# A change to a kernel

A Trainium2 kernel in raw Bass. Each change is traced through the code before it is run; then its result is given, and at the end why.

## The inputs

The reference program's inputs, by name, type and shape:

~~~text
x: float32 [4, 32, 128, 128]
L0_conv_norm1_w: float32 [1]
L0_conv_norm1_b: float32 [1]
L0_conv_Kcw: float32 [1, 32, 32, 17, 2]
L0_conv_Ksw: float32 [32, 1]
L0_conv_Qcw: float32 [1, 32, 32, 17, 2]
L0_conv_Qsw: float32 [32, 1]
L0_conv_Vcw: float32 [1, 32, 32, 17, 2]
L0_conv_Vsw: float32 [32, 1]
L0_conv_Pcw: float32 [32, 1, 64, 33, 2]
L0_conv_Psw: float32 [1, 32]
L0_conv_attn_w: float32 [1]
L0_conv_attn_b: float32 [1]
L0_conv_norm2_w: float32 [1]
L0_conv_norm2_b: float32 [1]
L0_conv_m0cw: float32 [1, 1, 64, 33, 2]
L0_conv_m0sw: float32 [1, 1]
L0_conv_m1cw: float32 [1, 1, 64, 33, 2]
L0_conv_m1sw: float32 [1, 1]
L0_conv_mon_w: float32 [1]
L0_conv_mon_b: float32 [1]
L1_attn_Wq: float32 [128, 128]
L1_attn_Wk: float32 [128, 128]
L1_attn_Wv: float32 [128, 128]
L1_ffn_gate_w: float32 [64, 128]
L1_ffn_gate_b: float32 [64]
L1_ffn_weight1: float32 [64, 129, 512]
L1_ffn_weight2: float32 [64, 513, 128]
~~~

## The kernel

This version passes the check below. Parts that the changes do not touch are left out, as marked.

~~~python
import numpy as np
import concourse.bass as bass
from concourse import mybir
from collections import defaultdict
from contextlib import ExitStack
F32 = mybir.dt.float32
F16 = mybir.dt.float16
BF16 = mybir.dt.bfloat16
ALU = mybir.AluOpType
ACT = mybir.ActivationFunctionType
AX = mybir.AxisListType
B, T, H, W = 4, 32, 128, 128
N = B * T
NH = 32
KY, KX = 64, 33
M = KY * KX
LK, LX = 32, 17
ML = LK * LX
NLC = -(-ML // 128)
NR = 6
MR = M // NR
NQ = 8
NEB = 5
ROW_BANKS = (0, 2, 3)
MADE = {"e": 1, "c": 2, "g8": 3, "rc": 4, "rim": 5, "xl": 6, "xs": 7,
        "xe": 8, "ct": 9, "sd": 10, "p": 11, "pb": 12, "pbt": 13, "mt": 14, "pbar": 15}
ONCE = {"ct": 1, "g8": 2, "is": 3, "xlt": 4, "gram": 5, "pt": 6, "mix0": 7, "mix1": 8, "fold": 9, "gram1": 10, "var1": 11, "gram2": 12, "var2": 13}
GW, GE = 4, 16384
EPS = 1e-5
TOK = H * T
NT = T
D = W
EX, HID, TOPK = 64, 512, 8
EG = 4
NEG = -1e30
SCALE = float(D) ** -0.5
QUP, KUP = 16.0, 1024.0
UB = 72
CHUNK_COLUMNS = 1152
LIFT = 8.0
AUP = 64.0
def first_unit(g):
    return g * (g + 1)
def attention_plan():
    chunks, first, last = defaultdict(list), {}, {}
    s = left = UB * B
    for b in reversed(range(B)):
        for g in reversed(range(8)):
            due = UB * b + first_unit(g) - 3
            if s > due:
                s, left = due, CHUNK_COLUMNS
            last[b, g] = s
            for k in reversed(range(g + 1)):
                for t in reversed(range(4)):
                    w = 512 if k < g else 128 * (t + 1)
                    if w > left:
                        s, left = s - 1, CHUNK_COLUMNS + 512 * (s <= 12)
                    chunks[s].insert(0, (b, g, t, k))
                    left -= w
            first[b, g] = s
    want, jobs, made = [], {}, {}
    for b in range(B):
        for a in range(4):
            ready = UB * (b - 1) + 14 + 6 * a if b else first[0, 0] - 7 + 3 * a
            for i in range(2):
                want.append((first[b, 2 * a] - 2, ready, ("kt", b, a, i), None))
            for n in (2 * a, 2 * a + 1):
                want.append((first[b, n] - 1, ready, ("qp", b, n, 0), ("kt", b, a, 1)))
        for g in range(8):
            want.append((UB * b + first_unit(g) - 2, last[b, g] + 1, ("m", b, g, 0), ("qp", b, g, 0)))
            for h in range(2):
                want.append((UB * b + first_unit(g + 2), UB * b + first_unit(g + 1) + 2, ("out", b, g, h), None))
    s = min(w[1] for w in want)
    while want:
        able = [w for w in want if w[1] <= s and (w[3] is None or w[3] in made)]
        if able:
            job = min(able)
            want.remove(job)
            jobs[s] = job[2]
            made[job[2]] = s
            assert s <= job[0], (s, job)
        s += 1
    return jobs, chunks
CONST_LAYOUT = [("ident", 128), ("ones", 128), ("group", 128), ("mask", 128), ("fh", 66), ("fwr", 132), ("fwi", 132),
                ("ih", 128), ("iw", 128)]
# ... lines 86 to 108 left out
    def __init__(self, eng, sem):
        self.eng, self.sem, self.base, self.n = eng, sem, 0, 0
    def later(self, ins):
        self.n += 1
        ins.then_inc(self.sem, 1)
        self.eng.wait_ge(self.sem, self.base + self.n)
def conv_attn_hybrid(nc, io, out):
    with ExitStack() as ctx:
        def sb(name, shape):
            return ctx.enter_context(nc.sbuf_tensor(name, shape, F32))
        sems = {}
        def sem(name):
            if name not in sems:
                sems[name] = ctx.enter_context(nc.semaphore(name))
            return sems[name]
        CW = sum(w for _, w in CONST_LAYOUT)
        U = sb("U", [128, N, W])
        V = sb("V", [128, 128 * 128])
        A = sb("A", [128, 2 * KX, N])
        Z = sb("Z", [128, 3, M])
        DB = sb("DB", [128, 3, 512])
        CST = sb("CST", [128, CW])
        ST = sb("ST", [128, N, 6])
        MI = sb("MI", [128, 2128])
        PS = ctx.enter_context(nc.psum_tensor("PS", [128, 8, 512], F32))
        e_dram = nc.dram_tensor("e_planes", (NR, NH, 3, MR), F32, kind="Internal").ap()
        x_dram = nc.dram_tensor("x_planes", (NR, N, 3, MR), F32, kind="Internal").ap()
# ... lines 136 to 147 left out
        def mi(width):
            at[0] += width
            assert at[0] <= 2128
            return MI[:, at[0] - width:at[0]]
        CT = mi(3 * NLC * NH).rearrange("p (c k n) -> p c k n", c=3, k=NLC)
# ... lines 153 to 155 left out
        PAR = {n: par[:, i:i + 1] for i, n in enumerate(
# ... lines 157 to 167 left out
        WS = mi(8 * 128).rearrange("p (k n) -> p k n", k=8)
        XN = Uf[:, 0:3072].rearrange("p (c i w) -> p c i w", c=3, i=8)
        XQ = Uf[:, 3072:5120].rearrange("p (c i w) -> p c i w", c=2, i=8)
        XE = Uf[:, 0:2 * M].rearrange("p (c m) -> p c m", c=2)
        XEk = Uf[:, 0:2 * M].rearrange("p (c k x) -> p c k x", c=2, x=KX)
        XL = Uf[:, 4224:5312].rearrange("p (c m) -> p c m", c=2)
        XET = Uf[:, 5376:9600].rearrange("p (k n) -> p k n", n=N)
        XLT = Uf[:, 9600:11520].rearrange("p (c k n) -> p c k n", c=3, k=NLC)
        ZP = [Uf[:, o:o + 2048].rearrange("p (n s) -> p n s", n=16) for o in (0, 2048, 5376, 7424)]
        SD = Uf[:, 12928:13952].rearrange("p (n s) -> p n s", n=NH)
        SE = Uf[:, 13952:14976].rearrange("p (n s) -> p n s", n=NH)
        PT = Uf[:, 8448:9472].rearrange("p (g s) -> p g s", g=NQ)
        EB = Uf[:, 9600:9600 + 3 * MR * NEB].rearrange("p (c k m) -> p c k m", c=NEB, k=3)
        YB = Uf[:, 0:8448].rearrange("p (c b k m) -> p c b k m", c=2, b=B, k=3)
        XR = Af.rearrange("p (c b k m) -> p c b k m", c=2, b=B, k=3)
        SG = Uf[:, 10880:12928].rearrange("p (k n) -> p k n", n=128)
        SG2 = SG[:, 0, :]
        WR = MI[:, 0:4 * KX].rearrange("p (l x c) -> p l x c", l=2, c=2)
        WN = MI[:, 4 * KX:6 * KX].rearrange("p (l x) -> p l x", l=2)
        wrow = MI[0:1, 624:880].rearrange("p (l k c) -> p l k c", l=2, c=2)
        AM = Af.rearrange("p (c x n) -> p c x n", c=2, n=N)
        dc_part, image_var, image_rstd, image_diag = WS[:, 2, :], WS[:, 3, :], WS[:, 6, :], WS[:, 7, :]
        MV = WS[:, 0:2, :].rearrange("p k n -> p (k n)")
        root_args = [rc[:, 0:4], istat[:, 2:3], WS[:, 3, :], WS[:, 5, :], image_var, image_var, WS[:, 3, :]]
        XS = Af[:, 0:M]
        WP = V[0:NH, 0:2 * M].rearrange("p (k x c) -> p k x c", k=KY, c=2)
        QKV = V[0:NH, 4224:7488].rearrange("p (w k x c) -> p w k x c", w=3, k=LK, c=2)
        P3 = V[0:NH, 7488:13824].rearrange("p (k m) -> p k m", k=3)
        CR = V[0:NH, 13824:14368]
        CI = V[0:NH, 14368:14912]
# ... lines 198 to 204 left out
        KHL, QHL, XHL = ([[sets[6 * p + 2 * c + i][0][:, sets[6 * p + 2 * c + i][1]:sets[6 * p + 2 * c + i][1] + 2048].bitcast(F16)
                           for i in range(2)] for p in range(2)] for c in range(3))
        XHL = [[x.rearrange("p (t d) -> p t d", d=D) for x in pair] for pair in XHL]
        ident16, mask16 = (WS[:, 4, 64 * i:64 * i + 64].bitcast(BF16) for i in range(2))
        identh = WS[:, 5, 0:64].bitcast(F16)
        AF = [Af, Z[:].rearrange("p c m -> p (c m)")]
        PSf = PS[:].rearrange("p b w -> p (b w)")
        EX32 = [AF[1][:, 1024 * i:1024 * i + 1024] for i in range(2)]
        EHI = [AF[1][:, 2048 + 512 * i:2560 + 512 * i].bitcast(F16) for i in range(3)]
        ELO = [DB[:, i, :].bitcast(F16) for i in range(3)]
        OTS = CST[:, 512:1024]
        OTM = [AF[1][:, 5744 + 260 * i:6004 + 260 * i].rearrange("p (j d) -> p j d", j=2) for i in range(2)]
        AHL = [AF[1][:, 4096 + 64 * i:4160 + 64 * i].bitcast(F16) for i in range(2)]
        WV = AF[1][:, 4224:4354]
# ... lines 219 to 230 left out
        gwn = AF[1][0:EX, 5216:5344]
        gbs = AF[1][:, 5344:5345]
        top8 = AF[1][:, 5352:5360]
        stf = ST[:].rearrange("p n k -> p (n k)")
        poolT = stf[:, 0:EX * B + 28]
        b2n = AF[1][:, 5616:5744]
        outE = AF[1][:, 5744:6256].rearrange("p (q b o) -> p q b o", q=2, b=2)
        NF2, NTR, NIM = 11, 17, 32
        BY_DVE = {g for g in range(NTR) if g % 8 == 7}
        def rows_by(layer, k):
            by = lambda l, i: "i1_dve" if i % 5 in ((1, 3) if l == 1 else (2,)) else "i1_sc"
            mine = by(layer, k)
            return mine, sum(by(l, i) == mine for l in range(1, layer + 1) for i in range(NIM if l < layer else k + 1))
        NU = UB * B
        jobs, chunks = attention_plan()
        slots = range(min(jobs), max(jobs) + 4)
        row = [jobs[s] for s in slots if s in jobs]
        turn = {j: n for n, j in enumerate(row)}
        chunk_no = {c: n for n, c in enumerate(c for s in slots for c in chunks[s])}
        kind_no = {j: sum(i[0] == j[0] for i in row[:n]) for n, j in enumerate(row)}
        group_no = {(b, g): 8 * b + g for b in range(B) for g in range(8)}
        units = [(b, g, j) for b in range(B) for g in range(8) for j in range(2 * g + 2)]
        def key_tiles(u):
            b, g, j = units[u]
            at, out = 0, []
            for k in (2 * j, 2 * j + 1):
                q = 128 * max(0, k - 4 * g)
                out.append((k, q, at, 512 - q))
                at += 512 - q
            return out
        def width(u):
            return sum(w for _, _, _, w in key_tiles(u))
        def prep_slot(b, c):
            return UB * (b - 1) + 3 + 3 * c if b else slots.start + 3 * (c // 2)
        def stage(b, c):
            return Af[:, 512 * c:512 * c + 512] if b == 0 else AF[1][:, 3584:4096]
        XTS = [DB[:, 0, :], DB[:, 1, :], DB[:, 2, :], stf[:, 0:512]]
        LG = [Af[:, 0:TOK], Af[:, TOK:2 * TOK]]
        LR = [AF[1][:, 0:TOK], V[:, 3 * TOK:4 * TOK]]
        MN = AF[1][:, 0:TOK].rearrange("p (t e) -> p t e", e=2 * EX)
        VG = V[:].rearrange("p (c k x) -> p c k x", c=4, k=2)
        W1B = VG[:, :, 0, :].rearrange("p c (e h) -> p c e h", e=EG)
        W2B = VG[:, :, 1, :].rearrange("p c (e k o) -> p c e k o", e=EG, k=4)
        B1T = MI[:, 0:EX * 4].rearrange("p (e k) -> p e k", k=4)
        HB = WS[:, 2, :].rearrange("p (c x) -> p c x", c=2)
        HG = [WS[:, 3, 0:96], WS[:, 6, 0:96]]
        OT = WS[:, 4:6, :].rearrange("p k n -> p (k n)").rearrange("p (b e) -> p b e", b=B)
        HP = [DB[:, 0, :], DB[:, 1, :]]
        RB = [DB[:, 2, 0:D], DB[:, 2, D:2 * D]]
        NG = EX // EG
        def sync_l1(sp):
            sp.wait_ge(sem("l1_start"), 1)
            sp.dma_start(B1T, io["L1_ffn_weight1"][:, D, :].rearrange("e (p k) -> p e k", k=4)).then_inc(sem("b1_in"), 16)
            sp.wait_ge(sem("pv_mm"), NU)
            for g in range(NG):
                if g == 3:
                    sp.wait_ge(sem("gate_ready"), 2)
                if g >= 4:
                    sp.wait_ge(sem("e2_mm"), g - 3)
                e = slice(EG * g, EG * g + EG)
                sp.dma_start(W1B[:, g % 4], io["L1_ffn_weight1"][e, 0:D, :].rearrange("e d h -> d e h")).then_inc(sem(f"ew_in{g % 4}"), 16)
                sp.dma_start(W2B[:, g % 4].rearrange("p e k o -> p e (k o)"),
                             io["L1_ffn_weight2"][e, 0:HID, :].rearrange("e (p k) o -> p e (k o)", k=4)).then_inc(sem(f"ew_in{g % 4}"), 16)
            for s in range(8):
                sp.wait_ge(sem("fin_ready"), 4 * s + 4)
                for b in range(2 * (s // 4), 2 * (s // 4) + 2):
                    i = T * b + 8 * (s % 4)
                    sp.dma_start(out_nat[:, i:i + 8, :], U[:, i:i + 8, :]).then_inc(sem("out_done"), 16)
            sp.wait_ge(sem("out_done"), 16 * 4 * B)
        def tensor_l1(pe):
            pe.wait_ge(sem("l1w_in"), 16 * 8)
            pe.wait_ge(sem("fold_ready"), 1)
            pe.matmul(PS[:, 1, 0:128], WN3[:, 0, :], WN3[:, 1, :], start=True, stop=True)
            pe.transpose(PS[:, 1, 128:256], WN3[:, 2, :], ident)
            pe.transpose(PS[:, 1, 384:384 + EX], gwn, ident[0:EX, 0:EX]).then_inc(sem("wt_mm"), 1)
            pe.wait_ge(sem("wt_ready"), 1)
            def spare_bank(job):
                n = turn[job]
                if n:
                    before = row[n - 1]
                    done = {"kt": "kt_ev", "qp": "ql_ev", "m": "ml_ev", "out": "os_ev"}[before[0]]
                    pe.wait_ge(sem(done), kind_no[before] + 1)
            def turn_tokens(job):
                _, b, a, i = job
                pe.wait_ge(sem("tl_ready"), 8 * b + 2 * a + 2)
                for t in range(8):
                    mm = pe.transpose(PS[:, 7, :].bitcast(F16)[:, 128 * t:128 * t + 128], XHL[b % 2][i][:, 8 * a + t, :], identh)
                mm.then_inc(sem("kt_mm"), 1)
            def project(job):
                _, b, n, _ = job
                t = slice(512 * n, 512 * n + 512)
                pe.wait_ge(sem("kt_ev"), 8 * b + 2 * (n // 2) + 2)
                pe.matmul(PS[:, 7, :], AHL[0], KHL[b % 2][0][:, t], start=True, stop=False)
                pe.matmul(PS[:, 7, :], AHL[0], KHL[b % 2][1][:, t], start=False, stop=False)
                pe.matmul(PS[:, 7, :], AHL[1], KHL[b % 2][0][:, t], start=False, stop=True).then_inc(sem("qp_mm"), 1)
            def turn_maxima(job):
                _, b, g, _ = job
                pe.wait_ge(sem("mr_ready"), group_no[b, g] + 1)
                for t in range(4):
                    mm = pe.matmul(PS[0:1, 7, 128 * t:128 * t + 128], mr[:, g % 2, t:t + 1], ident, start=True, stop=True)
                mm.then_inc(sem("m_mm"), 1)
            def weigh_out(job):
                _, b, g, h = job
                pe.wait_ge(sem("sums_ev"), group_no[b, g] + 1)
                for j in range(2):
                    mm = pe.matmul(PS[:, 7, 256 * j:256 * j + 130], OTS[:, 256 * h + 128 * j:256 * h + 128 * j + 128], WV, start=True, stop=True)
                mm.then_inc(sem("out_mm"), 1)
            def top_scores(c):
                b, g, t, k = c
                pe.wait_ge(sem("ql_ev"), 8 * b + g + 1)
                if chunk_no[c] >= 2:
                    pe.wait_ge(sem("ch_ev"), chunk_no[c] - 1)
                n, o = 4 * g + t, PS[:, 4 + chunk_no[c] % 2, :]
                q, keys = QHL[b % 2][0][:, 128 * n:128 * n + 128], KHL[b % 2][0]
                if k < g:
                    mm = pe.matmul(o, q, keys[:, 512 * k:512 * k + 512], start=True, stop=True)
                else:
                    w = 128 * t + 128
# ... lines 349 to 351 left out
            def scores(u, i):
                b, g, j = units[u]
                if i == 0:
                    pe.wait_ge(sem("ml_ev"), group_no[b, g] + 1)
                    if u >= 2:
                        pe.wait_ge(sem("hi_ev"), u - 1)
# ... lines 358 to 366 left out
                if i:
                    mm.then_inc(sem("st_mm"), 1)
            def weigh(u, i):
                b, g, j = units[u]
# ... lines 371 to 383 left out
            for s in slots:
                left = list(chunks[s])
                behind = {1: (1,), 2: (0, 2), 3: (0, 2, 3)}.get(len(left), (0, 1, 2, 3))
                for i in range(4):
                    if i < 2 and 0 <= s < NU:
                        scores(s, i)
                    if i >= 2 and 0 <= s - 2 < NU:
                        weigh(s - 2, i - 2)
                    if left and i in behind:
                        top_scores(left.pop(0))
                for c in left:
                    top_scores(c)
                if s in jobs:
                    job = jobs[s]
                    spare_bank(job)
                    if job[0] == "kt":
                        turn_tokens(job)
                    elif job[0] == "qp":
                        project(job)
                    elif job[0] == "m":
                        turn_maxima(job)
                    else:
                        weigh_out(job)
            def gate_bank(n):
                if n >= 4:
                    pe.wait_ge(sem(f"g_ev{n % 2}"), (n - 4) // 2 + 1)
            def logits(c):
                for h in range(2):
                    pe.wait_ge(sem(f"g_ev{h}"), c + 1)
                if c >= 2:
                    pe.wait_ge(sem("lg_ev"), c - 1)
                for h in range(2):
                    mm = pe.matmul(PS[64 * h:64 * h + 64, 4 + c % 2, :], gwT, XTS[(2 * c + h) % 4], start=True, stop=True)
                mm.then_inc(sem("lg_mm"), 1)
            for c in range(16):
# ... lines 419 to 443 left out
            def hidden(g):
                pe.wait_ge(sem(f"ew_in{g % 4}"), 32 * (g // 4 + 1))
                if g >= 2:
                    pe.wait_ge(sem("hp_ready"), g - 1)
                for e in range(EG):
                    mm = pe.matmul(PS[32 * e:32 * e + 32, g % 2, :], poolT[:, B * (EG * g + e):B * (EG * g + e) + 32], W1B[:, g % 4, e, :], start=True, stop=True)
                mm.then_inc(sem("e1_mm"), 1)
            def turn_hidden(g):
                pe.wait_ge(sem("hp_ready"), g + 1)
                if g >= 2:
                    pe.wait_ge(sem("h_ev"), g - 1)
                for k in range(4):
                    mm = pe.transpose(PS[:, 2 + g % 2, 128 * k:128 * k + 128], HP[g % 2][:, k:HID:4], ident)
                mm.then_inc(sem("ht_mm"), 1)
            def result(g):
                pe.wait_ge(sem("hg_ready"), g + 1)
                if g >= 2:
                    pe.wait_ge(sem("rb_ready"), g - 1)
                for k in range(4):
                    for e in range(EG):
                        mm = pe.matmul(PS[32 * e:32 * e + 32, 4 + g % 2, 0:D], HG[g % 2][:, 16 * e + 4 * k:16 * e + 4 * k + 32],
                                       W2B[:, g % 4, e, k, :], start=(k == 0), stop=(k == 3))
                mm.then_inc(sem("e2_mm"), 1)
            def turn_result(g):
                pe.wait_ge(sem("rb_ready"), g + 1)
                if g >= 2:
                    pe.wait_ge(sem("ot_ev"), g - 1)
                pe.transpose(PS[:, 6 + g % 2, 0:128], RB[g % 2], ident).then_inc(sem("rt_mm"), 1)
# ... lines 472 to 493 left out
        def pool_l1(pool, pool_steps):
            pool.wait_ge(sem("norm_ready"), 1)
            def normalize(b, c):
                x = stage(b, c).rearrange("p (t d) -> p t d", d=D)
                if b:
                    pool.wait_ge(sem("tl_ready"), 8 * b + c)
                    pool.wait_ge(sem("pv_mm"), UB * (b - 1))
                for t in range(4):
                    n = NT * b + 4 * c + t
                    ins = pool.tensor_scalar(x[:, t, :], U[:, n, :], tka[:, n:n + 1], tkb[:, n:n + 1], ALU.mult, ALU.add)
                pool_steps.later(ins)
                pool_steps.later(pool.memset(x[:, :, 0:1], 32.0 * KUP))
                pool.tensor_copy(XHL[b % 2][0][:, 4 * c:4 * c + 4, :], x).then_inc(sem("xh_pool"), 1)
            def add_out(job):
                _, b, g, h = job
                n = kind_no[job]
                pool.wait_ge(sem("os_ev"), n + 1)
                pool.wait_ge(sem("rd_ready"), n + 1)
                x = OTM[n % 2][:, :, 0:128]
                for j in range(2):
                    ins = pool.tensor_scalar(x[:, j], x[:, j], rd[:, n % 2, j:j + 1], None, ALU.mult)
                pool_steps.later(ins)
                u = U[:, NT * b + 4 * g + 2 * h:NT * b + 4 * g + 2 * h + 2, :]
                pool.tensor_tensor(u, u, x, ALU.add).then_inc(sem("or_ready"), 1)
# ... lines 518 to 524 left out
        def scalar_l1(act):
            def root8():
                act.wait_ge(sem("var_ready"), 8 + root8.n)
                act.activation(WS[:, 1, :], WS[:, 3, :], ACT.Sqrt).then_inc(sem("root_ready"), 1)
                root8.n += 1
            root8.n = 0
            root8()
            def cast_high(c):
                act.wait_ge(sem("xn_dve"), c // 2 + 1)
                act.activation(XHL[0][0][:, 4 * c:4 * c + 4, :], stage(0, c).rearrange("p (t d) -> p t d", d=D), ACT.Copy).then_inc(sem("xh_act"), 1)
            def exponentials(u):
                w = width(u)
                s = PSf[:, 1024 * (u % 2):1024 * (u % 2) + w]
                act.wait_ge(sem("st_mm"), u + 1)
                if u >= 2:
                    act.wait_ge(sem("lo_ev"), u - 1)
                act.activation(EX32[u % 2][:, 0:w], s, ACT.Exp, scale=SCALE / (QUP * KUP), bias=pb).then_inc(sem("ex_ev"), 1)
                if u >= 3:
                    act.wait_ge(sem("pv_mm"), u - 2)
                act.activation(EHI[u % 3][:, 0:w], s, ACT.Exp, scale=SCALE / (QUP * KUP), bias=pb).then_inc(sem("hi_ev"), 1)
            def take_sums(u):
                b, g, j = units[u]
                act.wait_ge(sem("pv_mm"), u + 1)
                if group_no[b, g]:
                    act.wait_ge(sem("out_mm"), 2 * group_no[b, g])
                act.activation(OTS, PS[:, 6, :], ACT.Copy).then_inc(sem("sums_ev"), 1)
            cast_high(0)
            for s in slots:
                if 0 <= s < NU:
                    exponentials(s)
                if 0 <= s - 2 < NU and units[s - 2][2] == 2 * units[s - 2][1] + 1:
                    take_sums(s - 2)
                if s in jobs:
                    kind, b, x, y = job = jobs[s]
                    if kind == "kt":
                        act.wait_ge(sem("kt_mm"), kind_no[job] + 1)
                        act.activation(KHL[b % 2][y][:, 1024 * x:1024 * x + 1024], PS[:, 7, :].bitcast(F16), ACT.Copy).then_inc(sem("kt_ev"), 1)
                    elif kind == "qp":
                        act.wait_ge(sem("qp_mm"), kind_no[job] + 1)
                        act.activation(QHL[b % 2][0][:, 512 * x:512 * x + 512], PS[:, 7, :], ACT.Copy, scale=QUP / (AUP * KUP)).then_inc(sem("qh_ev"), 1)
                    elif kind == "m":
                        act.wait_ge(sem("m_mm"), kind_no[job] + 1)
                        act.activation(QHL[b % 2][0][0:1, 512 * x:512 * x + 512], PS[0:1, 7, :], ACT.Copy, scale=-1.0 / (32.0 * KUP)).then_inc(sem("mh_ev"), 1)
                    else:
                        n = kind_no[job]
                        act.wait_ge(sem("out_mm"), n + 1)
                        if n >= 2:
                            act.wait_ge(sem("or_ready"), n - 1)
                        act.activation(OTM[n % 2], PS[:, 7, :].rearrange("p (j d) -> p j d", j=2)[:, :, 0:130], ACT.Copy).then_inc(sem("os_ev"), 1)
                for c in range(2, 8, 2):
                    if prep_slot(0, c) == s:
                        cast_high(c)
            root8()
            act.wait_ge(sem("coef_ready"), 1)
            def norm_chunk(c):
                i = NT * (2 * (c // 8) + 1) + 4 * (c % 8)
                for j in range(i, i + 4):
                    ins = act.activation(U[:, j, :], U[:, j, :], ACT.Identity, scale=tkr[:, j:j + 1], bias=tkn[:, j:j + 1])
                ins.then_inc(sem("xn_ready1"), 1)
            def gate_exp(q):
                act.wait_ge(sem("gm_ready"), q + 1)
                act.activation(LG[q], LG[q], ACT.Exp, bias=gmx[:, q, 0:1], accum_out=gmx[:, q, 1:2]).then_inc(sem("gexp_ready"), 1)
            norm_chunk(0)
            for c in range(16):
# ... lines 589 to 591 left out
                if c >= 2:
                    act.wait_ge(sem("lg_mm"), c - 1)
                act.activation(XTS[(2 * c + 1) % 4], PS[:, (2 * c + 1) % 4, :], ACT.Copy).then_inc(sem("g_ev1"), 1)
                if c == 9:
                    gate_exp(0)
            gate_exp(1)
            for q in range(2):
                for g in range(1, 8, 2):
                    act.wait_ge(sem("g_mm"), 32 + 8 * q + g + 1)
                    if q:
                        act.wait_ge(sem("pool_mm"), 1)
                    act.activation(AF[1][:, 512 * g:512 * g + 512], PS[:, g % 4, :], ACT.Copy).then_inc(sem("g_ev1"), 1)
            for s in range(NG + 1):
                if s < NG:
                    act.wait_ge(sem("e1_mm"), s + 1)
                    if s >= 2:
                        act.wait_ge(sem("ht_mm"), s - 1)
                    act.activation(HP[s % 2], PS[:, s % 2, :], ACT.Copy).then_inc(sem("hp_ready"), 1)
                if s >= 1:
                    g = s - 1
# ... lines 612 to 632 left out
        def vector_l1(dve, st, image_stats, row_moments):
            later = st.later
            def token_norm(ready):
                row_moments()
                m, e, v = WS[:, 0, :], WS[:, 1, :], WS[:, 3, :]
                later(dve.tensor_tensor(v, m, m, ALU.mult))
                later(dve.tensor_tensor(v, e, v, ALU.subtract))
                dve.tensor_scalar(v, v, EPS, None, ALU.add).then_inc(sem("var_ready"), 1)
                dve.wait_ge(sem("root_ready"), ready)
                later(dve.reciprocal(tkr, e))
                later(dve.scalar_tensor_tensor(tkn, m, -1.0, tkr, ALU.mult, ALU.mult))
# ... lines 644 to 650 left out
            def normalize(b, c):
                x = stage(b, c).rearrange("p (t d) -> p t d", d=D)
                for t in range(4):
                    n = NT * b + 4 * c + t
                    ins = dve.tensor_scalar(x[:, t, :], U[:, n, :], tka[:, n:n + 1], tkb[:, n:n + 1], ALU.mult, ALU.add)
                later(ins)
                dve.memset(x[:, :, 0:1], 32.0 * KUP).then_inc(sem("xn_dve"), 1)
            def split_low(b, c):
                n = 8 * b + c
                if b or c % 2:
                    dve.wait_ge(sem("xh_pool"), 4 + 8 * (b - 1) + c + 1 if b else c // 2 + 1)
                else:
                    dve.wait_ge(sem("xh_act"), c // 2 + 1)
                x = stage(b, c).rearrange("p (t d) -> p t d", d=D)
                hi, lo = (y[:, 4 * c:4 * c + 4, :] for y in XHL[b % 2])
                dve.tensor_tensor(lo, x, hi, ALU.subtract).then_inc(sem("tl_ready"), 1)
            def take_top(c):
                b, g, t, k = c
                dve.wait_ge(sem("ch_mm"), chunk_no[c] + 1)
                if t == k == 0 and group_no[b, g] >= 2:
                    dve.wait_ge(sem("mr_ready"), group_no[b, g] - 1)
                w = 512 if k < g else 128 * t + 128
                dve.tensor_reduce(bm[:, g % 2, t, k:k + 1], PS[:, 4 + chunk_no[c] % 2, 0:w], AX.X, ALU.max).then_inc(sem("ch_ev"), 1)
                if t == 3 and k == g:
                    dve.wait_ge(sem("ch_ev"), chunk_no[c] + 1)
                    if group_no[b, g] >= 2:
                        dve.wait_ge(sem("m_mm"), group_no[b, g] - 1)
                    dve.tensor_reduce(mr[:, g % 2, :], bm[:, g % 2, :, 0:g + 1], AX.X, ALU.max).then_inc(sem("mr_ready"), 1)
            def low_halves(u):
                w = width(u)
                dve.wait_ge(sem("ex_ev"), u + 1)
                dve.wait_ge(sem("hi_ev"), u + 1)
                if u >= 3:
                    dve.wait_ge(sem("pv_mm"), u - 2)
                dve.tensor_tensor(ELO[u % 3][:, 0:w], EX32[u % 2][:, 0:w], EHI[u % 3][:, 0:w], ALU.subtract).then_inc(sem("lo_ev"), 1)
            def finish_job(job):
                kind, b, x, y = job
                t = slice(512 * x, 512 * x + 512)
                if kind == "qp":
                    dve.wait_ge(sem("qh_ev"), kind_no[job] + 1)
                    dve.scalar_tensor_tensor(QHL[b % 2][1][:, t], PS[:, 7, :], QUP / (AUP * KUP), QHL[b % 2][0][:, t], ALU.mult, ALU.subtract).then_inc(sem("ql_ev"), 1)
                elif kind == "m":
                    dve.wait_ge(sem("mh_ev"), kind_no[job] + 1)
                    dve.scalar_tensor_tensor(QHL[b % 2][1][0:1, t], PS[0:1, 7, :], -1.0 / (32.0 * KUP), QHL[b % 2][0][0:1, t], ALU.mult, ALU.subtract).then_inc(sem("ml_ev"), 1)
                elif kind == "out":
                    n = kind_no[job]
                    dve.wait_ge(sem("os_ev"), n + 1)
                    dve.reciprocal(rd[:, n % 2, :], OTM[n % 2][:, :, 128]).then_inc(sem("rd_ready"), 1)
            def out_stats(job):
                _, b, g, h = job
                dve.wait_ge(sem("or_ready"), kind_no[job] + 1)
                for n in range(NT * b + 4 * g + 2 * h, NT * b + 4 * g + 2 * h + 2):
                    ins = dve.bn_stats(ST[:, n, :], U[:, n, :])
                return ins
# ... lines 705 to 726 left out
            def norm_chunk(c):
                i = NT * 2 * (c // 8) + 4 * (c % 8)
                for j in range(i, i + 4):
                    ins = dve.tensor_scalar(U[:, j, :], U[:, j, :], tkr[:, j:j + 1], tkn[:, j:j + 1], ALU.mult, ALU.add)
                ins.then_inc(sem("xn_ready0"), 1)
            def take_logits(c):
                dve.wait_ge(sem("lg_mm"), c + 1)
                dve.tensor_scalar(LG[c // 8][:, 512 * (c % 8):512 * (c % 8) + 512], PS[:, 4 + c % 2, :], gbs, -3e38, ALU.add, ALU.max,
                                  accum_out=bmax[:, c:c + 1]).then_inc(sem("lg_ev"), 1)
                if c % 8 == 7:
                    q = c // 8
                    dve.wait_ge(sem("lg_ev"), c + 1)
                    later(dve.tensor_reduce(gmx[:, q, 0:1], bmax[:, 8 * q:8 * q + 8], AX.X, ALU.max))
                    dve.tensor_scalar(gmx[:, q, 0:1], gmx[:, q, 0:1], -1.0, None, ALU.mult).then_inc(sem("gm_ready"), 1)
            def pooled(q):
                return dve.tensor_copy(poolT[:, 0:EX * B].rearrange("p (e b) -> p e b", b=B)[:, :, 2 * q:2 * q + 2],
                                       PS[:, 6, 128 * q:128 * q + 128].rearrange("p (b e) -> p e b", b=2))
# ... lines 744 to 774 left out
            def take_hidden(g):
                dve.wait_ge(sem("ht_mm"), g + 1)
                if g >= 2:
                    dve.wait_ge(sem("hg_ready"), g - 1)
                dve.tensor_tensor(HB[:, g % 2, :].rearrange("p (e k b) -> p e k b", e=EG, k=4),
                                  PS[:, 2 + g % 2, :].rearrange("p (k e r b) -> p r e k b", k=4, e=EG, b=B)[:, 0],
                                  B1T[:, EG * g:EG * g + EG, :].unsqueeze(3).broadcast_to([128, EG, 4, B]), ALU.add).then_inc(sem("h_ev"), 1)
            def take_result(g):
                dve.wait_ge(sem("e2_mm"), g + 1)
                if g >= 2:
                    dve.wait_ge(sem("rt_mm"), g - 1)
                dve.tensor_copy(RB[g % 2], PS[:, 4 + g % 2, 0:D]).then_inc(sem("rb_ready"), 1)
            def place_result(g):
                dve.wait_ge(sem("rt_mm"), g + 1)
                dve.tensor_copy(OT[:, :, EG * g:EG * g + EG], PS[:, 6 + g % 2, 0:128].rearrange("p (e r b) -> p r b e", e=EG, b=B)[:, 0]).then_inc(sem("ot_ev"), 1)
# ... lines 790 to 812 left out
        def value_products(eng, k):
            r = k // NQ
            eng.wait_ge(sem(f"e_in{k % NEB}"), 64 * (k // NEB + 1))
            if k % NQ == 0:
                eng.wait_ge(sem(f"xr_modes{r % 2}"), 64 * (r // 2 + 1))
            if k >= 2:
                eng.wait_ge(sem("v_mm"), k - 1)
            eng.tensor_tensor(YB[:, k % 2].rearrange("p b k m -> p b (k m)"), XR[:, r % 2].rearrange("p b k m -> p b (k m)"),
                              EB[:, k % NEB].rearrange("p k m -> p (k m)").unsqueeze(1).broadcast_to([128, B, 3 * MR]),
                              ALU.mult).then_inc(sem("y_dve"), 1)
        def score_products(eng, z):
            h, k = z // (3 * NLC), z // 3 % NLC
            xc, wc = ((2, 0), (1, 1), (0, 2))[z % 3]
            w = min(128, ML - 128 * k)
            if z >= 4:
                eng.wait_ge(sem("s_mm"), z - 3)
            eng.tensor_tensor(ZP[z % 4][0:w], XLT[0:w, xc, k, :].unsqueeze(1).broadcast_to([w, 16, N]),
                              CT[0:w, wc, k, 16 * h:16 * h + 16].unsqueeze(2).broadcast_to([w, 16, N]),
                              ALU.mult).then_inc(sem("zp_dve"), 1)
        def emptied(eng, what, g, rounds=0, groups=0):
            eng.wait_ge(sem(f"{what}{g % 2}"), rounds * ((groups + 1 - g % 2) // 2) + g // 2 + 1)
        def all_emptied(eng, what, rounds, groups):
            eng.wait_ge(sem(f"{what}0"), rounds * ((groups + 1) // 2))
            eng.wait_ge(sem(f"{what}1"), rounds * (groups // 2))
        def forward_evacs(eng, layer, mmsem, scale):
            odd = eng.engine == nc.scalar.engine
            for g in range(int(odd), NF2, 2):
                eng.wait_ge(sem(mmsem), max(layer - 1, 0) * NF2 + g + 1)
                n = 3 if g < NF2 - 1 else 2
                j0 = 1 if g == 0 else 0
# ... lines 843 to 888 left out
            def load_modes(r, n):
                if r >= 2:
                    sp.wait_ge(sem("y_dve"), NQ * (r - 1))
                sp.dma_start(XR[32 * n:32 * n + 32, r % 2].rearrange("p b k m -> p b (k m)"), x_dram[r].rearrange("(b s) k m -> s b (k m)", b=B)
                             ).then_inc(sem(f"xr_modes{r % 2}"), 16)
# ... lines 894 to 952 left out
        def _(pe):
            pe.wait_ge(sem("consts_in"), 16)
            def half_forward(layer, k, src, bank_evac):
                if k >= 4:
                    pe.wait_ge(sem(bank_evac), k - 3 + 32 * layer)
                for j in range(4):
                    mm = pe.matmul(PS[:, k % 4, 66 * j:66 * j + 128], src(j), fh_wide, start=True, stop=True)
                mm.then_inc(sem("f1_mm"), 1)
            def forward(layer, mmsem):
                pe.wait_ge(sem("a_ready"), layer + 1)
                for g in range(NF2):
                    if g >= 4:
                        emptied(pe, "f2_ev", g - 4, layer, NF2)
                    for j in range(3):
                        ky = 3 * g + j
                        o = PS[:, g % 4, 132 * j:132 * j + 132]
                        pe.matmul(o, A[:, ky, :], cst["fwr"], start=True, stop=False)
                        mm = pe.matmul(o, A[:, KX + ky, :], cst["fwi"], start=False, stop=True)
                    mm.then_inc(sem(mmsem), 1)
            def weighted_modes(layer):
                pe.wait_ge(sem("z_ready"), layer + 1)
                def squares(g):
                    pe.wait_ge(sem("am_ev"), NTR * (layer - 1) + g + 1)
                    for x in range(2 * g, min(2 * g + 2, KX)):
                        mm = pe.matmul(PS[:, 4, 0:128], AM[:, 0, x, :], AM[:, 0, x, :] if x else dc_part, start=x == 0, stop=x == KX - 1)
                    return mm
# ... lines 979 to 991 left out
                pe.wait_ge(sem("dg_ready"), layer)
                pe.matmul(PS[:, 6, 0:128], ones, image_diag, start=True, stop=True).then_inc(sem("once_mm"), 1)
            def plain_modes(layer):
                pe.wait_ge(sem("z_ready"), layer + 1)
                for g in range(NTR):
                    if g >= 4:
                        emptied(pe, "tr_ev", g - 4, layer, NTR)
                    for i in range(4 * g, min(4 * g + 4, 2 * KX)):
                        c, kx = divmod(i, KX)
                        mm = pe.matmul(PS[:, g % 4, 128 * (i % 4):128 * (i % 4) + 128], Zk[:, c:c + 2, :, kx], ident,
                                       is_transpose=True, start=True, stop=True)
                    mm.then_inc(sem("tr_mm"), 1)
                all_emptied(pe, "tr_ev", layer + 1, NTR)
            def inverse(layer):
# ... lines 1006 to 1009 left out
                def rows_out(k):
                    if layer:
                        done, n = rows_by(layer, k)
                        pe.wait_ge(sem(done), n)
                    else:
                        pe.wait_ge(sem("i1_ev"), k + 1)
                def rows(k):
                    if k >= 3:
                        rows_out(k - 3)
                    for j in range(4):
                        mm = pe.matmul(PS[0:66, ROW_BANKS[k % 3], 128 * j:128 * j + 128], A_modes[:, :, 4 * k + j], cst["ih"],
                                       start=True, stop=True)
                    mm.then_inc(sem("i1_mm"), 1)
                def columns(k):
                    rows_out(k)
                    if k >= 4:
                        pe.wait_ge(sem("i2_ev"), 32 * layer + k - 3)
                    for j in range(4):
                        mm = pe.matmul(PS[:, 4 + k % 4, 128 * j:128 * j + 128], DB[0:66, k % 3, 128 * j:128 * j + 128],
                                       cst["iw"][0:66, :], start=True, stop=True)
                    mm.then_inc(sem("i2_mm"), 1)
# ... lines 1031 to 1051 left out
            pe.wait_ge(sem("once_dve"), MADE["g8"])
            pe.matmul(PS[:, 6, 0:8], cst["group"], G8, start=True, stop=True).then_inc(sem("once_mm"), 1)
            pe.wait_ge(sem("once_dve"), MADE["rc"])
            pe.matmul(PS[:, 6, 16:17], SG[:, 4, :], ones[:, 0:1], start=True, stop=True)
# ... lines 1056 to 1095 left out
            pe.wait_ge(sem("once_dve"), MADE["pbt"])
            pe.matmul(PS[:, 7, 0:1], Pbt, beta, start=True, stop=True).then_inc(sem("once_mm"), 1)
            pe.wait_ge(sem("pt_ev"), 2)
            for k in range(NR * NQ):
# ... lines 1100 to 1129 left out
            pe.wait_ge(sem("i2_ev"), 32)
            pe.matmul(PS[:, 7, 0:256], ones, MV, start=True, stop=True).then_inc(sem("mv_mm"), 1)
            for layer in (1, 2):
                for k in range(32):
# ... lines 1134 to 1140 left out
            pe.wait_ge(sem("mv_ready"), 2)
            pe.matmul(PS[:, 0, 0:256], ones, MV, start=True, stop=True).then_inc(sem("mv_mm"), 1)
            tensor_l1(pe)
        @block.scalar
        def _(act):
            st = Steps(act, sem("act_step"))
            def root():
                root.n += 1
                act.wait_ge(sem("var_ready"), root.n)
                v = root_args[root.n - 1]
                act.activation(v, v, ACT.Sqrt).then_inc(sem("root_ready"), 1)
            root.n = 0
            for c in range(16):
# ... lines 1154 to 1157 left out
                for k in range(2 * c, 2 * c + 2):
                    act.wait_ge(sem("f1_mm"), k + 1)
                    act.activation(A[:, :, 4 * k:4 * k + 4].rearrange("p k n -> p n k"), PS[:, k % 4, 0:264].rearrange("p (n k) -> p n k", n=4), ACT.Copy).then_inc(sem("f1_ev"), 1)
            root()
            root()
            act.wait_ge(sem("alpha_ready"), 1)
            forward_evacs(act, 0, "f2_mm_x", alpha)
            act.wait_ge(sem("x_beta"), 1)
            act.activation(XE, Z[:, 0:2, :], ACT.Copy, scale=float(np.sqrt(2.0))).then_inc(sem("xe_scaled"), 1)
            for g in range(9):
                act.wait_ge(sem("xet_mm"), g + 1)
                w = 512 if g < 8 else 128
                act.activation(Uf[:, 5376 + 512 * g:5376 + 512 * g + w], PS[:, g % 3, 0:w], ACT.Copy).then_inc(sem("xet_ev"), 1)
            act.wait_ge(sem("once_dve"), MADE["rim"])
            act.wait_ge(sem("xi_in"), 64)
# ... lines 1173 to 1179 left out
            for h in range(2):
                act.activation(PT[:, 4 * h:4 * h + 4, :].rearrange("p n s -> p (n s)"), PS[:, 2 + h, :], ACT.Copy).then_inc(sem("pt_ev"), 1)
            act.wait_ge(sem("x_out"), 48)
            for r in range(NR):
                act.wait_ge(sem("v_mm"), NQ * (r + 1))
                act.activation(Z[:, 2, MR * r:MR * r + MR], PS[:, 3 * (r % 2), 0:MR], ACT.Copy).then_inc(sem("k1_ready"), 1)
            Um = U[:].rearrange("p n w -> p w n")
            for g in range(1, 32, 2):
                act.wait_ge(sem("mx_mm"), g + 1)
                act.activation(Um[:, 4 * g:4 * g + 4, :], PS[:, g % 4, :].rearrange("p (w n) -> p w n", w=4), ACT.Copy).then_inc(sem("mx_ev1"), 1)
            def weigh_modes(layer):
                for g in range(NTR):
                    if g not in BY_DVE:
                        act.wait_ge(sem("tr_mm"), layer * NTR + g + 1)
                        for x in range(2 * g, min(2 * g + 2, KX)):
                            ins = act.activation(AM[:, :, x, :], PS[:, g % 4, 256 * (x % 2):256 * (x % 2) + 256].rearrange("p (c n) -> p c n", c=2),
                                                 ACT.Copy, scale=WR[:, layer - 1, x, 0:1])
                        ins.then_inc(sem("am_act"), 1)
            def inverse_evacs(layer):
                for g in range(1, NTR, 2) if layer == 0 else ():
                    act.wait_ge(sem("tr_mm"), layer * NTR + g + 1)
                    act.activation(Af[:, 512 * g:512 * (g + 1)], PS[:, g % 4, :], ACT.Copy).then_inc(sem("tr_ev1"), 1)
                if layer:
                    weigh_modes(layer)
                    root()
                    act.wait_ge(sem("rs_ready"), layer)
                for k in range(NIM):
# ... lines 1207 to 1216 left out
                    else:
                        act.activation(DB[0:66, k % 3, :], PS[0:66, ROW_BANKS[k % 3], :], ACT.Copy).then_inc(sem("i1_ev"), 1)
                    if layer == 1:
                        if k >= 2:
# ... lines 1221 to 1224 left out
            def gelu(k):
                act.wait_ge(sem("y1_ready"), k + 1)
                v = Vn[:, 4 * k:4 * k + 4, :]
                act.activation(v, v, ACT.Gelu).then_inc(sem("src_ready"), 1)
# ... lines 1229 to 1300 left out
            def half_evac(layer, k):
                dve.wait_ge(sem("f1_mm"), 32 * layer + k + 1)
                dve.tensor_copy(A[:, :, 4 * k:4 * k + 4].rearrange("p k n -> p n k"), PS[:, k % 4, 0:264].rearrange("p (n k) -> p n k", n=4)).then_inc(sem("f1_ev"), 1)
# ... lines 1304 to 1414 left out
            def value_sums(r):
                m = slice(MR * r, MR * r + MR)
                dve.wait_ge(sem("k1_ready"), r + 1)
                if r == 0:
                    dve.wait_ge(sem("x_out"), 48)
                dve.tensor_tensor(Z[:, 0, m], Z[:, 2, m], PS[:, 3 * (r % 2) + 2, 0:MR], ALU.subtract)
                later(dve.tensor_tensor(Z[:, 1, m], Z[:, 2, m], PS[:, 3 * (r % 2) + 1, 0:MR], ALU.add))
                dve.tensor_scalar(Z[:, 2, m], Z[:, 0, m], -1.0, None, ALU.mult).then_inc(sem("zv_ev"), 1)
# ... lines 1423 to 1439 left out
            def transposed_evacs(layer):
                for g in range(0, NTR, 2):
                    dve.wait_ge(sem("tr_mm"), layer * NTR + g + 1)
                    w = 512 if g < NTR - 1 else 256
                    dve.tensor_copy(Af[:, 512 * g:512 * g + w], PS[:, g % 4, 0:w]).then_inc(sem("tr_ev0"), 1)
            def image_stats(src, k):
                for j in range(4):
                    ins = dve.bn_stats(ST[:, 4 * k + j, :], src[:, 4 * k + j, :])
                return ins
            def row_moments():
                s = ST[:].rearrange("p n k -> p k n")
                t, m, e = WS[:, 2, :], WS[:, 0, :], WS[:, 1, :]
                later(dve.tensor_tensor(m, s[:, 1], s[:, 4], ALU.add))
                later(dve.tensor_scalar(m, m, 0.5, None, ALU.mult))
                later(dve.tensor_tensor(e, s[:, 2], s[:, 5], ALU.add))
                later(dve.tensor_scalar(e, e, 1.0 / 128, None, ALU.mult))
                for i in (1, 4):
                    later(dve.scalar_tensor_tensor(t, s[:, i], 0.5, s[:, i], ALU.mult, ALU.mult))
                    later(dve.tensor_tensor(e, e, t, ALU.add))
# ... lines 1459 to 1584 left out
_INS = ['x', 'L0_conv_norm1_w', 'L0_conv_norm1_b', 'L0_conv_Kcw', 'L0_conv_Ksw', 'L0_conv_Qcw', 'L0_conv_Qsw', 'L0_conv_Vcw',
# ... lines 1586 to 1588 left out
def kernel(**inputs):
# ... lines 1590 to 1594 left out
    for name in _INS:
        a = _np.ascontiguousarray(inputs[name])
        arrays[f"in_{name}"] = a
        io[name] = nc.dram_tensor(f"in_{name}", a.shape, mybir.dt.from_np(a.dtype), kind="ExternalInput").ap()
    c = shape_constants()
    arrays["in_consts"] = c
    io["consts"] = nc.dram_tensor("in_consts", c.shape, F32, kind="ExternalInput").ap()
    out = nc.dram_tensor("out_0", (B, T, H, W), F32, kind="ExternalOutput").ap()
# ... lines 1603 to 1606 left out
~~~

## The check

Each version is built for the chip and then run in the instruction-level simulator with its race detector on. The run must end, and the outputs must be finite and agree with the reference within bounds. A version can fail by a data race, a semaphore race, a deadlock, NaN or inf, wrong values, a read of memory that it has not written, or a refusal by the build. The simulator fills memory that was never written with NaN and refuses most reads of bytes that still belong to an earlier tile. The race detector takes semaphore waits and drains, with what follows from them, as order. Queue order serves between TensorE's matmuls and transposes, except in the row-tile case below; on another engine it does not order a compute instruction's write after an earlier compute instruction's read, whatever the distance. It also counts as data races, when nothing orders them, two engines on one PSUM bank and 32-partition quadrant, reads included; two matmuls from different row tiles of one tiling mode into one bank and quadrant; and two Pool instructions in which different Q7 cores both read or both write the same 16 partitions, the cores being counted from each operand's start partition. A wait on an engine's compute instruction covers its earlier compute instructions. Most reads of SBUF or PSUM bytes last written under another tensor's name are refused, padding included.

## Change 1, to the kernel above

~~~diff
--- before.py
+++ after.py
@@ -61,11 +61,9 @@
     want, jobs, made = [], {}, {}
     for b in range(B):
         for a in range(4):
-            ready = UB * (b - 1) + 14 + 6 * a if b else first[0, 0] - 7 + 3 * a
-            for i in range(2):
-                want.append((first[b, 2 * a] - 2, ready, ("kt", b, a, i), None))
+            ready = UB * (b - 1) + 14 + 6 * a if b else first[0, 0] - 5 + 3 * a
             for n in (2 * a, 2 * a + 1):
-                want.append((first[b, n] - 1, ready, ("qp", b, n, 0), ("kt", b, a, 1)))
+                want.append((first[b, n] - 1, ready, ("qp", b, n, 0), None))
         for g in range(8):
             want.append((UB * b + first_unit(g) - 2, last[b, g] + 1, ("m", b, g, 0), ("qp", b, g, 0)))
             for h in range(2):
@@ -281,6 +279,18 @@
         def sync_l1(sp):
             sp.wait_ge(sem("l1_start"), 1)
             sp.dma_start(B1T, io["L1_ffn_weight1"][:, D, :].rearrange("e (p k) -> p e k", k=4)).then_inc(sem("b1_in"), 16)
+            for b in range(B):
+                for a in range(4):
+                    if b >= 2 and a == 0:
+                        sp.wait_ge(sem("st_mm"), UB * (b - 1))
+                    for i in range(2):
+                        if b == i == 0:
+                            sp.wait_ge(sem("xh_act"), a + 1)
+                            sp.wait_ge(sem("xh_pool"), a + 1)
+                        else:
+                            sp.wait_ge(sem("tl_ready"), 8 * b + 2 * a + 2)
+                        sp.dma_start(KHL[b % 2][i][:, 1024 * a:1024 * a + 1024].rearrange("p (t q) -> p t q", q=128),
+                                     XHL[b % 2][i][:, 8 * a:8 * a + 8, :].rearrange("p t d -> p (t d)"), transpose=True).then_inc(sem(f"kt_in{a}"), 16)
             sp.wait_ge(sem("pv_mm"), NU)
             for g in range(NG):
                 if g == 3:
@@ -308,18 +318,12 @@
                 n = turn[job]
                 if n:
                     before = row[n - 1]
-                    done = {"kt": "kt_ev", "qp": "ql_ev", "m": "ml_ev", "out": "os_ev"}[before[0]]
+                    done = {"qp": "ql_ev", "m": "ml_ev", "out": "os_ev"}[before[0]]
                     pe.wait_ge(sem(done), kind_no[before] + 1)
-            def turn_tokens(job):
-                _, b, a, i = job
-                pe.wait_ge(sem("tl_ready"), 8 * b + 2 * a + 2)
-                for t in range(8):
-                    mm = pe.transpose(PS[:, 7, :].bitcast(F16)[:, 128 * t:128 * t + 128], XHL[b % 2][i][:, 8 * a + t, :], identh)
-                mm.then_inc(sem("kt_mm"), 1)
             def project(job):
                 _, b, n, _ = job
                 t = slice(512 * n, 512 * n + 512)
-                pe.wait_ge(sem("kt_ev"), 8 * b + 2 * (n // 2) + 2)
+                pe.wait_ge(sem(f"kt_in{n // 2}"), 32 * (b + 1))
                 pe.matmul(PS[:, 7, :], AHL[0], KHL[b % 2][0][:, t], start=True, stop=False)
                 pe.matmul(PS[:, 7, :], AHL[0], KHL[b % 2][1][:, t], start=False, stop=False)
                 pe.matmul(PS[:, 7, :], AHL[1], KHL[b % 2][0][:, t], start=False, stop=True).then_inc(sem("qp_mm"), 1)
@@ -396,9 +400,7 @@
                 if s in jobs:
                     job = jobs[s]
                     spare_bank(job)
-                    if job[0] == "kt":
-                        turn_tokens(job)
-                    elif job[0] == "qp":
+                    if job[0] == "qp":
                         project(job)
                     elif job[0] == "m":
                         turn_maxima(job)
@@ -556,10 +558,7 @@
                     take_sums(s - 2)
                 if s in jobs:
                     kind, b, x, y = job = jobs[s]
-                    if kind == "kt":
-                        act.wait_ge(sem("kt_mm"), kind_no[job] + 1)
-                        act.activation(KHL[b % 2][y][:, 1024 * x:1024 * x + 1024], PS[:, 7, :].bitcast(F16), ACT.Copy).then_inc(sem("kt_ev"), 1)
-                    elif kind == "qp":
+                    if kind == "qp":
                         act.wait_ge(sem("qp_mm"), kind_no[job] + 1)
                         act.activation(QHL[b % 2][0][:, 512 * x:512 * x + 512], PS[:, 7, :], ACT.Copy, scale=QUP / (AUP * KUP)).then_inc(sem("qh_ev"), 1)
                     elif kind == "m":
~~~

### Trace

1. The diff, hunk by hunk.
 - `attention_plan`: the `("kt", ...)` jobs go, the batch-0 `ready` moves from `first[0, 0] - 7 + 3 * a` to `first[0, 0] - 5 + 3 * a`, and `qp` loses its prerequisite.
 - `sync_l1`: 32 transposing DMAs from `XHL[b % 2][i]` to `KHL[b % 2][i]`, 1024 f16 columns each, incrementing `kt_in{a}`; waits on `st_mm`, `xh_act`, `xh_pool`, `tl_ready`.
 - `spare_bank`, `turn_tokens`, `project`: the PE transposes into bank 7 go; `project` waits `kt_in{n // 2}` for `32 * (b + 1)`.
 - PE dispatch: the `kt` arm goes.
 - `scalar_l1`: the `kt` evacuation and `kt_ev` go.

2. Layout. The removed code placed `XHL[i][:, 8a+t, :]` transposed at columns `1024a + 128t`. The DMA views the destination as `p (t q)` and the source as `p (t d)`, so d lands on partitions and q in block t: the same placement if the DMA transposes the whole 128 by 1024 operand. The data are two-byte, the issuer is SP, the target is SBUF and there are 128 partitions, which fits what the Trainium skill's page on DMA requires. All transposes come from one queue, so no second transposing stream exists in the printed lines. How the builder treats a 3-D destination is not shown.

3. Can KHL or XHL be overwritten too early? For b = 2, SP waits `st_mm >= 72`, so PE has finished the scores of batch 0 and everything before them, including `project` and `top_scores` on KHL[0]. For b = 3 the value is 144. The high half of XHL for batch b is rewritten by Pool after `pv_mm >= UB*(b-1)`, and the low half by DVE in `split_low`, behind its `xh_pool` wait on Pool's copy; PE reached that `pv_mm` count only after the `kt_in` waits of batch b-2's eight projections, so the DMA reads have ended. Both are ordered.

4. Plan values for batch 0, needed for the semaphore counts. Running the chunk loop backwards (from s = 53 at g = 7) gives first[0, 7..0] = 39, 26, 15, 8, 3, -1, -3, -4. Batch-0 `ready` is therefore -9, -6, -3, 0 for a = 0..3. The qp deadlines are -5, -4, -2, 2, 7, 14, 25, 38. Job m(0,0) is ready at `last + 1` = -2. The list scheduler yields:
 - slot -9: qp n=0; slot -8: qp n=1; slot -7: nothing able;
 - slot -6: qp n=2; slot -5: qp n=3; slot -3: qp n=4; slot -2: m g=0;
 - slot -1: qp n=5; slot 0: m g=1; slots 1 and 2: qp n=6 and n=7.
 Hence `slots.start` = `min(jobs)` = -9.

5. Could batch 1's increments satisfy batch 0's wait on `kt_in{a}`? Batch 1's DMAs wait `tl_ready >= 10` and up, from `split_low(1, 1)`, whose prep slot is 3 + 3 = 6. All batch-0 projections are placed by slot 2, and the chain `kt_in` → `qp_mm` → `qh_ev` → `ql_ev` passes through DVE. The DVE slot loop is left out, so its exact placement is not settled here. For b = 2 and 3 the `st_mm` wait already places PE past the earlier projections.

6. Does each `kt_in` wait get its increments? The question is the batch-0 order on ACT, as ACT both feeds the DMA and drains `project`. Feeding: SP, for b = 0, i = 0, does `sp.wait_ge(sem("xh_act"), a + 1)`. The increments of `xh_act` come only from `cast_high(c)`, c = 0, 2, 4, 6. `cast_high(0)` is issued before the loop. The others stand at the end of a slot: `if prep_slot(0, c) == s: cast_high(c)`, after the `if s in jobs` block.
 `prep_slot(0, c)` = `slots.start + 3 * (c // 2)`: c = 2 gives -6, c = 4 gives -3, c = 6 gives 0.

7. First trip, a = 0. Slot -9, qp n=0: PE waits `kt_in0 >= 32`. SP needs `xh_act >= 1` (cast_high(0), already issued), `xh_pool >= 1` and `tl_ready >= 2`. Nothing printed makes these depend on ACT's slot -9 work. ACT then waits `qp_mm >= 1`, which arrives. Slot -8 needs the same `kt_in0`. This trip runs.

8. Second trip, slot -6, qp n=2, `kind_no` = 2.
 - ACT reaches `if s in jobs` first and executes `act.wait_ge(sem("qp_mm"), 3)`.
 - The third `qp_mm` comes from `project` for n = 2, where PE waits `kt_in1 >= 32`.
 - `kt_in1` comes from SP's a = 1 DMAs, and SP sits at `xh_act >= 2`.
 - The second `xh_act` comes from `cast_high(2)`, which ACT issues in the same slot -6, but behind the `qp_mm` wait.
 The i = 1 DMA is blocked likewise: `tl_ready >= 4` needs `split_low(0, 2)`, which waits `xh_act >= 2`.
 ACT waits on PE, PE on SP, SP on ACT. No other increment of any of these semaphores is printed.

9. Was the same ordering harmless before? With the old numbers `slots.start` was -11 and `cast_high(2)` stood in slot -8. The old row was kt, kt, qp n=0, qp n=1 in slots -11 to -8, as qp n=1's deadline -4 beat kt a=1's -3. The a = 1 transposes came at slots -7 and -6, after the cast. The two kt jobs thus kept a = 1 work out of its own prep slot. With them gone, `ready` for a = 1 equals `slots.start + 3` and the two a = 0 jobs take only two slots, so qp n=2 falls exactly on the prep slot of c = 2. This does not depend on the value of `first[0, 0]`.

10. Remaining places. a = 2 meets the same pattern at slot -3 (qp n=4 before `cast_high(4)`), but is never reached. `spare_bank` still names the done semaphore of every remaining job kind.

11. Weighing. The cycle in step 8 is fixed by program order on three queues and holds on every schedule. Operand acceptance of the transposing DMA is a smaller unknown, and no unordered access was found in the printed lines. The forecast is that the run stops with ACT, PE and SP waiting on one another around slot -6.

Verdict before the run: it deadlocks (chance of passing: 4 in 100).

### Result

The version deadlocked.

~~~text
DeadlockException: Deadlock detected!
simulate(): machine quiescent with 35 timeline(s) still parked — deadlock:
  core 0 I-14000: parked on SemWait { wait: SyncWait { sync_type: semaphore, id: 193, ant_name: Some("qp_mm"), wait_mode: sem_ge_imm, wait_value: Some(3), wait_reg: None }, receive_overhead_ns: 8 }
  core 0 I-18248: parked on SemWait { wait: SyncWait { sync_type: semaphore, id: 131, ant_name: Some("xh_act"), wait_mode: sem_ge_imm, wait_value: Some(2), wait_reg: None }, receive_overhead_ns: 7 }
[cut]
~~~

## Trying a fix

Step 8 found this cycle. I-14000 is ACT at `qp_mm` 3, for the third projection in slot -6; I-18248 is SP at `xh_act` 2, before the DMAs for a = 1. The removal of the `kt` jobs put both in one slot; the repair spaces the projections behind the casts.

~~~diff
--- before.py
+++ after.py
@@ -62,5 +62,5 @@
     for b in range(B):
         for a in range(4):
-            ready = UB * (b - 1) + 14 + 6 * a if b else first[0, 0] - 5 + 3 * a
+            ready = UB * (b - 1) + 14 + 6 * a if b else first[0, 0] - 7 + 6 * a
             for n in (2 * a, 2 * a + 1):
                 want.append((first[b, n] - 1, ready, ("qp", b, n, 0), None))
~~~

Batch 0 gets `ready` -11, -5, 1 and 7. Its projections take slots -11, -10, -5, -4, 1, 2, 7 and 11, within their deadlines, while the casts return to -8, -5 and -2. Projections 2 and 3 keep the slots of the passing kernel, which speaks for the left-out DVE order. The first two projections already ran at `slots.start`. What remains is whatever the deadlock hid: wrong values from the 3-D transpose destination, or a race of a DMA. Chance of passing: 73 in 100.

The patched version passed the check.

The pass confirms that spacing batch 0's projections behind the casts cures the deadlock, and that the transposing DMAs pass; the patched version was not run on a chip. The patch takes back the shift from `- 7` to `- 5` and holds batch 0's later projections to slots 1, 2, 7 and 11, which narrows their choice of slots. That the DVE order allows this rested on left-out lines.

## Why change 1 failed

The deciding rule is program order in the printed queues: ScalarE cannot pass its own wait to reach a later instruction that feeds it. In the first passing kernel the `kt` jobs put the start at -11 and took slots -7 and -6, so that projection 2 came at -5, behind the cast at -8.

A chip would hang too; the Trainium skill's page on debugging hangs names unsatisfiable semaphore waits as a cause. No chip was run.

The trace in hindsight. The forecast was right. Step 8 decided it and holds, as do step 4's slots and step 9's old order.

Step 2 left open how the builder treats the 3-D transposing destination; the patched version, with the same DMA, built and passed. Step 5 rested on the left-out DVE loop; that pass, with the race detector on, leaves no semaphore race reported on `kt_in`, though the last batch-0 projection now stands at slot 11. Step 7 is borne out: the park at the third `qp_mm` means the first two projections ran. Step 10's second cycle, `qp` n = 4 against `cast_high(4)` at slot -3, is absent from the patched version, where that cast runs at slot -5 and that projection at slot 1.

To carry over. When jobs are removed from a slot plan whose first slot also dates other work, as `slots.start` dates `prep_slot`, recompute both and check that, within a slot and from slot to slot, no engine waits on a result that needs its own later instruction.
